# A change to a kernel

A Trainium2 kernel in raw Bass. Each change is traced through the code before it is run; then its result is given, and at the end why.

## The inputs

From the reference program:

~~~python
kernel_name = 'mk_macaron_d1_jaxref_r8_a9ba8a'
_drawn_inputs = setup_inputs
def setup_inputs(seed: int=0):
    np.random.seed(seed)
    _w = jnp.asarray
    def _L0_attn_setup():
        import jax, jax.numpy as jnp
        import numpy as np
        NUM_HEADS = 16
        key = jax.random.key(seed)
        x = jax.random.normal(key, (4, 256, 128), dtype=jnp.float32)
        return {'x': x}
    _L0_attn_in = _L0_attn_setup()
    def _L0_ffn_setup():
        import jax, jax.numpy as jnp
        import numpy as np
        D_MODEL = 128
        NUM_EXPERTS = 8
        TOP_K = 2
        B, S = (4, 256)
        key = jax.random.key(seed)
        ks = jax.random.split(key, 7)
        scale_in = 1.0 / np.sqrt(D_MODEL)
        scale_hid = 1.0 / np.sqrt(2 * D_MODEL)
        return {'x': jax.random.normal(ks[0], (B, S, D_MODEL), dtype=jnp.float32), 'Wg': jax.random.normal(ks[1], (D_MODEL, NUM_EXPERTS), dtype=jnp.float32) * scale_in, 'bg': jnp.zeros((NUM_EXPERTS,), dtype=jnp.float32), 'W1': jax.random.normal(ks[2], (NUM_EXPERTS, D_MODEL, 2 * D_MODEL), dtype=jnp.float32) * scale_in, 'b1': jnp.zeros((NUM_EXPERTS, 2 * D_MODEL), dtype=jnp.float32), 'W2': jax.random.normal(ks[3], (NUM_EXPERTS, 2 * D_MODEL, D_MODEL), dtype=jnp.float32) * scale_hid, 'b2': jnp.zeros((NUM_EXPERTS, D_MODEL), dtype=jnp.float32)}
    _L0_ffn_in = _L0_ffn_setup()
    _d = {'L0_attn_x': _L0_attn_in['x'], 'L0_ffn_Wg': _L0_ffn_in['Wg'], 'L0_ffn_bg': _L0_ffn_in['bg'], 'L0_ffn_W1': _L0_ffn_in['W1'], 'L0_ffn_b1': _L0_ffn_in['b1'], 'L0_ffn_W2': _L0_ffn_in['W2'], 'L0_ffn_b2': _L0_ffn_in['b2']}
    _x0 = _d['L0_attn_x']
    _d['L0_attn_x'] = jax.random.normal(jax.random.fold_in(jax.random.key(seed), 1), (16, 512, 128), dtype=_x0.dtype)
    del _x0
    return _d
def setup_inputs(seed=0):
    import zlib
    import numpy as np
    out = dict(_drawn_inputs(seed))
    spreads = {'L0_ffn_bg': (0.0, 0.1), 'L0_ffn_b1': (0.0, 0.1), 'L0_ffn_b2': (0.0, 0.1)}
    factors = {}
    for name, (base, spread) in spreads.items():
        noise = np.random.default_rng([zlib.crc32(name.encode()), seed]).standard_normal(out[name].shape)
        drawn = base * np.exp(spread * noise) if base else spread * noise
        out[name] = jnp.asarray(drawn.astype(out[name].dtype))
    for name, factor in factors.items():
        out[name] = (out[name] * factor).astype(out[name].dtype)
    return out
~~~

## The kernel

This version passes the check below. Parts that the changes do not touch are left out, as marked.

~~~python
from contextlib import ExitStack
import concourse.bass as bass
import numpy as np
from concourse import mybir
P = 128
S, T, D = 16, 512, 128
J = T // P
E, F = 8, 256
C = F // P
TOPK = 2
AHEAD = 2
SMALL = 4
CHUNKS = 4
PAIR = E // CHUNKS
H, HD = 16, 8
Q = 4
G = H // Q
W = P // Q
UNITS = J * 2
# ... lines 20 to 28 left out
GROUP = 0, NJOBS[0], sum(NJOBS)
WHOLE = S - NJOBS[0]
# ... lines 31 to 68 left out
def constants():
    c = np.zeros((P, NCONST), np.float32)
# ... lines 71 to 84 left out
def reached(eng, sem, value):
    if not isinstance(value, int) or value > 0:
        eng.wait_ge(sem, value)
# ... lines 88 to 115 left out
def build(nc, x_in, wg_in, bg_in, w1_rows, b1_in, w2_rows, b2_in, const_in, gates_dram, sorted_rows, tile_rows, out):
    with ExitStack() as ctx:
# ... lines 118 to 121 left out
        def sems(name, n):
            return [sem(f"{name}_{k}") for k in range(n)]
        X = sb("X", [P, S * J * D])
        weights = sb("weights", [P, E, 4, F], F32R)
        WG = sb("WG", [P, W])
        WG_last = sb("WG_last", [P, E])
        b2T = sb("b2T", [P, E])
        K = sb("K", [P, NCONST])
        ones = sb("ones", [P, P])
        ones16 = sb("ones16", [P, P], F16)
        zeros = sb("zeros", [P, D])
# ... lines 133 to 135 left out
        backward = K[:, BACKWARD:BACKWARD + E].unsqueeze(1).to_broadcast([P, J, E])
# ... lines 137 to 141 left out
        xn = sb("xn", [P, XNS, J, D])
# ... lines 143 to 163 left out
        after = sb("after", [P, J])
# ... lines 165 to 190 left out
        found = sb("found", [P, 2, TOPK, J, D])
# ... lines 192 to 198 left out
        xna = sb("xna", [P, J, D])
        summed = sb("summed", [P, D])
        b2 = summed[0:E, :]
        cent = sb("cent", [P, J, D])
# ... lines 203 to 205 left out
        equal, before, tied, ranks = [pairs[k // 2][:, k % 2 * J * E * E:(k % 2 + 1) * J * E * E].rearrange(
            "p (j e f) -> p j e f", j=J, e=E) for k in range(4)]
# ... lines 208 to 216 left out
        W1s = wide[:, 0:E * F].rearrange("p (e f) -> p e f", e=E)
        W2 = wide[:, E * F:2 * E * F].rearrange("p (e f) -> p e f", e=E)
        W1 = probs[:, 0:2, :, :].rearrange("p r o t -> p (r o t)").rearrange("p (e f) -> p e f", e=E)
        W1_last = probs[:, 2:4, :, :].rearrange("p r o t -> p (r o t)").rearrange("p (e f) -> p e f", e=E)
# ... lines 221 to 226 left out
        ps = ctx.enter_context(nc.psum_tensor("ps", [P, 8, T], F32))
# ... lines 228 to 244 left out
        def hidden_bank(m, c):
            return 2 * (score_pair(m % 2) if m < WHOLE * E else tile_pair(1, 2 - m % 2)) + c
# ... lines 247 to 252 left out
        names = """const_in b1_in w1_in_0 w1_in_1 w1_in_2 w1_in_3 w2_in_0 w2_in_1 w2_in_2 w2_in_3 small_in stored value_set set_up wg_set b2_turned b2_set
 w1_shifted w1_high w1_low w2_high w2_low
 f_mean f_rstd f_xn f_turned f_xnT f_xh f_xl f_logits f_logit_rows f_logits_turned f_lg f_before
# ... lines 256 to 265 left out
 a_turned a_operands a_scores a_probs a_mixed a_copied a_back a_recip a_normed a_added""".split()
        sm = {n: sem(n) for n in names}
# ... lines 268 to 275 left out
        w1_in = [sm["w1_in_0"], sm["w1_in_1"], sm["w1_in_2"], sm["w1_in_3"]]
# ... lines 277 to 280 left out
        def tokens(s, j=0, n=J):
            return X[:, bass.ds((s * J + j) * D, n * D)]
# ... lines 283 to 288 left out
        def tiles_stored(eng, t):
            eng.wait_ge(tile_stored[0], 16 * ((t + 1) // 2))
            eng.wait_ge(tile_stored[1], 16 * (t // 2))
        @block.sync
        def _(sp):
            def load(s, n):
                sp.dma_start(X[:, s * J * D:(s + n) * J * D].rearrange("p (s c) -> p s c", s=n), xs_in[:, s:s + n]).then_inc(x_loaded(s), 16)
            def clear_tails(y):
                sp.wait_ge(sm["g_zrow"], y + 1)
                for e in range(E):
                    at = nc.sync.value_load(zrow[0:1, y, e:e + 1], min_val=0, max_val=ROWS - 2 * T)
                    sp.dma_start(sorted_rows[y][bass.ds(at, 2 * T), :].rearrange("(p a j) d -> p a (j d)", p=P, j=1),
                                 zeros[:, :].unsqueeze(1).to_broadcast([P, 2 * J, D])).then_inc(tail_cleared[y], 16)
            def load_tile(t):
                y = tiles_of(t)
                if t in TILE0:
                    sp.wait_ge(sm["g_row"], y + 1)
                    sp.wait_ge(tail_cleared[y], 16 * E)
                    for q in range(GROUP[y], GROUP[y + 1]):
                        sp.wait_ge(sent[q % XNS], 16 * TOPK * J * (q // XNS + 1))
                    reached(sp, sm["c_added"], GROUP[y])
                reached(sp, sm["t_turned"], t - 2)
                at = nc.sync.value_load(row[0:1, y, tile_at(t):tile_at(t) + 1], min_val=0, max_val=ROWS - T)
                sp.dma_start(tile_rows_in[:, t % 3, :],
                             sorted_rows[y][bass.ds(at, T), :].rearrange("(p j) d -> p (j d)", j=J)).then_inc(tile_in[t % 3], 16)
            def store_tile(t):
                sp.wait_ge(sm["t_out"], t + 1)
                at = tile_at(t) * T
                sp.dma_start(tile_rows[tiles_of(t)][at:at + T, :].rearrange("(p j) d -> p (j d)", j=J), tile_out[:, t % 2, :]).then_inc(tile_stored[t % 2], 16)
            def store(s):
                sp.dma_start(xs_out[:, bass.ds(s, 1)],
                             tokens(s).rearrange("p (s c) -> p s c", s=1)).then_inc(sm["stored"], 16)
            def store_whole(n):
                sp.wait_ge(sm["f_added"], n + 1)
                store(seq_of(n))
            def store_sorted(q):
                sp.wait_ge(sm["c_added"], q + 1)
                store(sorted_seq(q))
            def store_gates(n):
                sp.wait_ge(sm["f_gate_rows"], n + 1)
                sp.dma_start(gates_dram[side(n)], gate_rows[:, side(n), :]).then_inc(sm["f_gates_stored"], 16)
            def spread_part(n, e):
                u = side(n)
                if e == 0:
                    sp.wait_ge(sm["f_gates_stored"], 16 * (n + 1))
                sp.dma_start(gates_on_all[u][:, e:e + AHEAD, :], gates_dram[u:u + 1, e:e + AHEAD, :].to_broadcast(
                    [P, AHEAD, T])).then_inc(gates_ahead[u] if e == 0 else gates_rest[u], 16)
            def spread_gates(n):
                store_gates(n)
                for e in range(0, E, AHEAD):
# ... lines 339 to 348 left out
            def nothing(i):
                pass
            def second_stream(i):
                if i == TILE0[1] + 11:
                    store_gates(WHOLE)
                    sp.wait_ge(sm["a_turned"], S * G)
                if TILE0[1] + 12 <= i < TILE0[1] + 12 + E // AHEAD:
                    spread_part(WHOLE, (i - TILE0[1] - 12) * AHEAD)
            def load_last(q):
                at = slice(q * PAIR, (q + 1) * PAIR)
                sp.dma_start(W1_last[:, at, :], w1_rows.rearrange("e d f -> d e f")[P - 1:P, at].to_broadcast([P, PAIR, F])).then_inc(w1_in[q], 16)
            def load_w2(q):
                at = slice(q * PAIR, (q + 1) * PAIR)
                sp.dma_start(W2[:, at, :].rearrange("p e (c d) -> p e c d", c=C),
                             w2_rows.rearrange("e (c p) d -> p e c d", c=C)[:, at]).then_inc(w2_in[q], 16)
            load(0, 1)
# ... lines 365 to 375 stand in the diff
            load_w2(1)
            load_w2(2)
            load_w2(3)
            load(2, 2)
            load(WHOLE, 1)
            store_gates(0)
            for e in range(0, E, AHEAD):
                sp.wait_ge(sm["w1_shifted"], CHUNKS if e else CHUNKS // 2)
                spread_part(0, e)
            for n in range(1, WHOLE):
                if n == 1:
                    sp.wait_ge(sm["w1_low"], CHUNKS)
                    sp.wait_ge(sm["w2_low"], CHUNKS)
                reached(sp, sm["f_scaled"], (n - 1) * E)
                spread_gates(n)
                if n < 4:
                    load(*((8, 4), (4, 3), (12, 4))[n - 1])
            sp.wait_ge(sm["set_up"], 3)
# ... lines 394 to 397 left out
            for n in range(WHOLE + 1, JOBS):
                sp.wait_ge(sm["f_scaled"], (n - 1) * E)
# ... lines 400 to 410 left out
            sp.wait_ge(sm["stored"], 16 * S)
# ... lines 412 to 428 left out
        def norm_rows_scaled(act, a, s, n, u, into, free):
# ... lines 430 to 432 left out
            for j in range(J):
                to, rows = into(tokens(s, j, 1), u, j)
                ins = nc.scalar.activation(to, rows, ACT.Identity, bias=offset[a][:, u, j:j + 1], scale=rstd[a][:, u, j:j + 1])
            ins.then_inc(sm[a + "xn"], 1)
        def each(column):
            return const(column).to_broadcast([P, J])
# ... lines 439 to 452 left out
        def ffn_turn(pe, n):
            pe.wait_ge(sm["f_xn"], n + 1)
            reached(pe, sm["f_xl"], n)
            if n == 0:
                pe.wait_ge(sm["set_up"], 2)
            if n == WHOLE:
                pe.wait_ge(sm["a_normed"], S * G // SIDES)
            elif n == WHOLE + 1:
                pe.wait_ge(sm["t_out"], TILE0[2])
            elif n > 2:
                pe.wait_ge(sm["f_added"], n - 2)
            for j in range(J):
                ins = nc.tensor.transpose(ps[:, rows_bank(n), j * P:(j + 1) * P], xnf[:, side(n), j, :], ident)
            ins.then_inc(sm["f_turned"], 1)
# ... lines 467 to 471 left out
        def ffn_logits(pe, n):
# ... lines 473 to 478 left out
            for j in range(J):
                ins = nc.tensor.matmul(ps[j * W:(j + 1) * W, TURN, 0:P], WG[:, :], xnT[:, j * P:(j + 1) * P],
                                       start=True, stop=True)
            ins.then_inc(sm["f_logits"], 1)
        def ffn_turn_logits(pe, n):
            pe.wait_ge(sm["f_logit_rows"], n + 1)
            nc.tensor.transpose(ps[:, TURN, P:2 * P], logit_rows[:, :], ident).then_inc(sm["f_logits_turned"], 1)
# ... lines 486 to 506 left out
        def ffn_hidden(pe, m):
# ... lines 508 to 513 left out
            for c in range(C):
                at = slice(c * P, (c + 1) * P)
                o = ps[:, hidden_bank(m, c), :]
# ... lines 517 to 523 left out
        def ffn_expert(pe, m):
            e = m % E
            o = ps[:, output_bank(m), :]
            if m == WHOLE * E + 1:
                pe.wait_ge(sm["t_y"], TILE0[2])
            reached(pe, sm["f_scaled"], m - 1)
            if m < E:
                pe.wait_ge(sm["w2_low"], m // PAIR + 1)
            for c in range(C):
                at = slice(c * P, (c + 1) * P)
                pe.wait_ge(sm["f_high"], m * C + c + 1)
                nc.tensor.matmul(o, weights[:, e, 2, at], high[:, third(m), c, :], start=(c == 0), stop=False)
                nc.tensor.matmul(o, weights[:, e, 3, at], high[:, third(m), c, :], start=False, stop=False)
            for c in range(C):
                at = slice(c * P, (c + 1) * P)
                pe.wait_ge(sm["f_low"], m * C + c + 1)
                ins = nc.tensor.matmul(o, weights[:, e, 2, at], low[:, third(m), c, :], start=False, stop=(c == C - 1))
            ins.then_inc(sm["f_expert"], 1)
# ... lines 542 to 566 left out
        def early_scalar(act, n, e):
            if e == 5 and early_at(n) is not None:
# ... lines 569 to 572 left out
                norm_rows_scaled(act, "r_", sorted_seq(q), q, q % 2,
                                 lambda rows, u, j: (xn[:, rows_slot(q), j, 0:D - 1], rows[:, 0:D - 1]), [])
            if e == 7 and early_at(n) is not None:
                q = early_at(n)
                act.wait_ge(sm["r_turned"], q + 1)
                act.wait_ge(sm["f_logits"], n + 3)
                nc.scalar.activation(xnT[:, :], ps[:, PREP, :], ACT.Copy).then_inc(sm["r_xnT"], 1)
            if e == 0 and early_at(n - 1) is not None:
                q = early_at(n - 1)
                act.wait_ge(sm["r_logits"], q + 1)
                reached(act, sm["r_taken"], q)
                nc.scalar.activation(rlg[:, :, :], logits_ps, ACT.Copy).then_inc(sm["r_lg"], 1)
            if e == 1 and early_at(n - 2) is not None:
                route_second(act, early_at(n - 2))
        def early_gpsimd(pool, n, e):
            if e == 3 and early_at(n) is not None:
                norm_pool(pool, "r_", early_at(n), early_at(n) % 2)
            if n < WHOLE - 1 and early_at(n - 2) is not None and e >= 4:
# ... lines 591 to 599 stand in the diff
                pe.wait_ge(sm["small_in"], 16 * SMALL)
                nc.tensor.transpose(ps[:, output_bank(0), 0:E], b2[:, :], ident[0:E, 0:E]).then_inc(sm["b2_turned"], 1)
                ffn_hidden(pe, 1)
# ... lines 603 to 629 stand in the diff
                            ffn_turn(pe, n + 2)
                        if e == 5:
                            ffn_logits(pe, n + 2)
                        if e == 6:
                            ffn_turn_logits(pe, n + 2)
                    early_tensor(pe, n, e)
                    if n == WHOLE - 2 and e == 7:
                        pe.wait_ge(sm["f_gate_rows"], WHOLE)
                        attn_means(pe, 0)
                    if n == WHOLE - 1:
                        if e == 5:
                            pe.wait_ge(sm["a_cent"], 1)
                            pe.wait_ge(sm["r_pos"], EARLY)
                            attn_turn(pe, 0)
                        if e == 6:
                            attn_scores(pe, 0)
                        if e == 7:
# ... lines 647 to 655 stand in the diff
            if q == 0:
                act.wait_ge(sm["b1_in"], 16)
            nc.scalar.activation(pair(weights, q)[:, :, 0, :], pair(W1s, q), ACT.Copy).then_inc(sm["w1_high"], 1)
        def second_half_of_w1(dve, q):
            dve.wait_ge(sm["w1_high"], q + 1)
            nc.vector.tensor_tensor(pair(weights, q)[:, :, 1, :], pair(W1s, q), pair(weights, q)[:, :, 0, :].bitcast(F32),
                                    ALU.subtract).then_inc(sm["w1_low"], 1)
        def first_half_of_w2(act, q):
            act.wait_ge(w2_in[q], 16)
            nc.scalar.activation(pair(weights, q)[:, :, 2, :], pair(W2, q), ACT.Copy).then_inc(sm["w2_high"], 1)
        def second_half_of_w2(pool, q):
            pool.wait_ge(sm["w2_high"], q + 1)
            nc.gpsimd.tensor_tensor(pair(weights, q)[:, :, 3, :], pair(W2, q), pair(weights, q)[:, :, 2, :].bitcast(F32),
                                    ALU.subtract).then_inc(sm["w2_low"], 1)
        def shift_wg(dve):
            dve.wait_ge(sm["small_in"], 16 * SMALL)
            nc.vector.tensor_tensor(WG[0:P - 1, 0:E], WG[0:P - 1, 0:E], WG_last[0:P - 1, :], ALU.subtract).then_inc(sm["wg_set"], 1)
# ... lines 673 to 675 left out
        def ffn_ranking(dve, n):
            dve.wait_ge(sm["f_lg"], n + 1)
            other = lg[:, :, :].unsqueeze(2).to_broadcast([P, J, E, E])
            own = lg[:, :, :].unsqueeze(3).to_broadcast([P, J, E, E])
# ... lines 680 to 684 left out
            nc.vector.tensor_tensor(below[:, :, :], lg[:, :, :], top[:, :].unsqueeze(2).to_broadcast([P, J, E]),
                                    ALU.subtract).then_inc(sm["f_below"], 1)
        def ffn_gating(dve, n):
# ... lines 688 to 699 left out
            nc.vector.scalar_tensor_tensor(gate[:, :, :], picked[:, :, :], 0.5,
                                           inv[:, :].unsqueeze(2).to_broadcast([P, J, E]), ALU.mult, ALU.mult).then_inc(sm["f_gate"], 1)
# ... lines 702 to 707 left out
        def ffn_norm_rows_scaled(act, n):
            norm_rows_scaled(act, "f_", seq_of(n), n, side(n), lambda rows, u, j: (xnf[:, u, j, 0:D - 1], rows[:, 0:D - 1]),
                             [("f_turned", before_on_side(n) + 1)] + ([("f_again", 1)] if n == WHOLE + 2 else []))
        def ffn_norm_rows(dve, n):
# ... lines 712 to 714 left out
            norm_rows(dve, "f_", seq_of(n), n, side(n), lambda rows, u, j: (xnf[:, u, j, 0:D - 1], rows[:, 0:D - 1]),
# ... lines 716 to 722 left out
        def ffn_vector(dve, first, last):
# ... lines 724 to 728 left out
            def halve(m):
                reached(dve, sm["f_expert"], m - 2)
                for c in range(C):
                    dve.wait_ge(sm["f_high"], m * C + c + 1)
                    nc.vector.scalar_tensor_tensor(low[:, third(m), c, :], ps[:, hidden_bank(m, c), :], 0.0,
                                                   high[:, third(m), c, :].bitcast(F32), ALU.max, ALU.subtract).then_inc(sm["f_low"], 1)
            def scale(m):
                n, e = m // E, m % E
                u = side(n)
                if e == 0:
                    if n == 0:
                        dve.wait_ge(sm["b2_set"], 1)
                    if n == WHOLE:
                        dve.wait_ge(sm["t_back"], TILE0[2])
                    dve.wait_ge(gates_ahead[u], 16 * uses(n))
                    reached(dve, sm["f_back"], before_on_side(n) + 1)
                    into = acc[:, u, :]
                else:
                    if n == WHOLE and e == 1:
                        tiles_stored(dve, TILE0[2])
                    reached(dve, sm["f_summed"], n * (E - 1) + (e - 2 if e > 2 else 0))
                    into = part[:, e % 2, :]
                if e == AHEAD:
                    dve.wait_ge(gates_rest[u], 16 * (E // AHEAD - 1) * uses(n))
                dve.wait_ge(sm["f_expert"], m + 1)
                nc.vector.scalar_tensor_tensor(into, ps[:, output_bank(m), :], b2T[:, e:e + 1], gates_on_all[u][:, e, :],
                                               ALU.add, ALU.mult).then_inc(sm["f_scaled"], 1)
# ... lines 756 to 776 stand in the diff
            for n in range(first, last):
                for e in range(E):
                    m = n * E + e
                    if m > first * E and m != 1:
                        scale(m - 1)
                    if 0 < m and m + 2 < last * E:
                        halve(m + 2)
# ... lines 784 to 799 stand in the diff
                    if n < last - 2:
                        if e == 0:
                            ffn_stats(dve, n + 2)
                        if e == 6:
                            ffn_low_rows(dve, n + 2)
                        if e == 7:
                            ffn_ranking(dve, n + 2)
                    if n == WHOLE - 2:
                        if e == 0:
                            norm_stats(dve, "a_", 0, 0, 0)
                        if e == 3:
                            attn_norm_rows(dve, 0)
                        if e == 6:
                            attn_sum(dve, 0)
                    if n == WHOLE - 1:
                        if e == 0:
# ... lines 816 to 831 left out
            scale(last * E - 1)
            if last == JOBS:
                total_up(last * E - 2)
                total_up(last * E - 1)
# ... lines 836 to 862 left out
        def ffn_weights(act, n):
            act.wait_ge(sm["f_below"], n + 1)
            reached(act, sm["f_picked"], n)
            nc.scalar.activation(weight[:, :, :], below[:, :, :], ACT.Exp).then_inc(sm["f_weight"], 1)
        def ffn_copy_gates(act, n):
            act.wait_ge(sm["f_gturned"], n + 1)
            reached(act, sm["f_gates_stored"], 16 * n)
            if n == WHOLE:
                act.wait_ge(sm["a_scores"], S * G * UNITS)
            nc.scalar.activation(gate_rows[:, side(n), :], ps[0:E, TURN, :], ACT.Copy).then_inc(sm["f_gate_rows"], 1)
        def ffn_scalar(act, first, last):
            def relu(m):
                if m in (WHOLE * E, WHOLE * E + 1):
                    act.wait_ge(sm["t_expert"], TILE0[2] - 1 + m % 2)
                reached(act, sm["f_expert"], m - 2)
                for c in range(C):
                    act.wait_ge(sm["f_hidden"], m * C + c + 1)
                    nc.scalar.activation(high[:, third(m), c, :], ps[:, hidden_bank(m, c), :], ACT.Relu).then_inc(sm["f_high"], 1)
            if first == 0:
# ... lines 882 to 903 stand in the diff
            for n in range(first, last):
                for e in range(E):
                    m = n * E + e
# ... lines 907 to 917 stand in the diff
                        ffn_copy_high(act, WHOLE + 1)
                    if m == WHOLE * E + 1:
# ... lines 920 to 926 stand in the diff
                        scale_half(act, GROUP[1] + at // TOPK, at % TOPK)
                    if n < last - 2:
                        if e == 3:
                            ffn_norm_rows_scaled(act, n + 2)
                        if e == 4:
                            ffn_copy_rows(act, n + 2)
                        if e == 5:
                            ffn_copy_high(act, n + 2)
                            ffn_copy_logits(act, n + 2)
                        if e == 6:
                            ffn_copy_turned(act, n + 2)
                    if e == (3 if n in (0, WHOLE) else 0) and n < last - 1:
                        ffn_weights(act, n + 1)
                    if n < WHOLE:
                        early_scalar(act, n, e)
        def ffn_ties(pool, n):
            pool.wait_ge(sm["f_equal"], n + 1)
            tri = K[:, TRI:TRI + E * E].unsqueeze(1).to_broadcast([P, J, E * E])
            nc.gpsimd.tensor_tensor(tied[:, :, :, :].rearrange("p j e f -> p j (e f)"),
                                    equal[:, :, :, :].rearrange("p j e f -> p j (e f)"), tri, ALU.mult).then_inc(sm["f_tied"], 1)
            pool.wait_ge(sm["f_before"], n + 1)
            pool.wait_ge(sm["f_tied"], n + 1)
            reached(pool, sm["f_rank"], n)
            nc.gpsimd.tensor_tensor(ranks[:, :, :, :], before[:, :, :, :], tied[:, :, :, :], ALU.add).then_inc(sm["f_ranks"], 1)
        def ffn_gpsimd(pool, first, last):
            def total_up(m):
                n, e = m // E, m % E
                pool.wait_ge(sm["f_scaled"], m + 1)
                reached(pool, sm["f_summed"], n * (E - 1) + e - 1)
# ... lines 956 to 969 stand in the diff
                    if (e >= 2 or (e == 0 and n > first)) and not added_by_vector(m - 1):
                        total_up(m - 1)
                    if n >= WHOLE:
                        c = sum(sum(job) for job in COLLECTS[:n - WHOLE]) + sum(COLLECTS[n - WHOLE][:e])
                        for at in range(c, c + COLLECTS[n - WHOLE][e]):
# ... lines 975 to 982 stand in the diff
                        ffn_ties(pool, n + 2)
                    if n == WHOLE - 2 and e == 1:
                        norm_pool(pool, "a_", 0, 0)
                    if n == WHOLE - 1 and e == 0:
                        attn_clear_rows(pool)
                    if n == WHOLE - 1 and e == 1:
                        attn_square_rows(pool, 0)
                    if n == WHOLE - 1 and e == 2:
                        attn_values(pool, 0)
            if last < JOBS:
                total_up(last * E - 1)
        def route_stats(dve, q):
            if q < GROUP[1]:
                dve.wait_ge(x_loaded(sorted_seq(q)), 16)
            else:
                dve.wait_ge(sm["a_added"], (sorted_seq(q) + 1) * G // SIDES)
            norm_stats(dve, "r_", sorted_seq(q), q, q % 2)
        def route_rows(dve, q):
# ... lines 1001 to 1003 left out
            norm_rows(dve, "r_", sorted_seq(q), q, q % 2, lambda rows, u, j: (xn[:, rows_slot(q), j, 0:D - 1], rows[:, 0:D - 1]),
# ... lines 1005 to 1010 left out
        def route_logits(pe, q):
            pe.wait_ge(sm["r_xnT"], q + 1)
            for j in range(J):
                ins = nc.tensor.matmul(logits_ps[:, j, :], xnT[:, j * P:(j + 1) * P], WG[:, 0:E], start=True, stop=True)
            ins.then_inc(sm["r_logits"], 1)
        def route_counts(pe, q):
# ... lines 1017 to 1020 left out
            for j in range(J):
                ins = nc.tensor.matmul(pos_ps[:, j:J, :], ones16[:, :],
                                       taken[:, u, j:j + 1, :].to_broadcast([P, J - j, E]),
                                       start=False, stop=(j == J - 1))
            ins.then_inc(sm["r_counted"], 1)
        def group_base(pe, y):
            last = GROUP[y + 1] - 1
            pe.wait_ge(sm["r_run"], last)
            nc.tensor.matmul(count_ps, ones16[:, :], taken[:, last % 2, 0, :], start=True, stop=True).then_inc(sm["g_base"], 1)
        def group_total(pe, y):
            last = GROUP[y + 1] - 1
            pe.wait_ge(sm["r_run"], last + 1)
            nc.tensor.matmul(count_ps, ones16[:, :], taken[:, 1 - last % 2, 0, :], start=True, stop=True).then_inc(sm["g_total"], 1)
# ... lines 1034 to 1095 left out
        def route_rank(dve, q, parts=range(3)):
            u = q % 2
            def column(t):
                return t[:, :].unsqueeze(2).to_broadcast([P, J, E])
# ... lines 1100 to 1131 left out
        def route_slots(dve, q):
            u = q % 2
            dve.wait_ge(sm["r_counted"], q + 1)
            start = K[:, START:START + E].unsqueeze(1).to_broadcast([P, J, E])
# ... lines 1136 to 1164 left out
        def group_tiles(dve, y):
            dve.wait_ge(sm["g_count"], y + 1)
            nc.vector.tensor_tensor(over[:, :, :], count[:, :].unsqueeze(2).to_broadcast([P, E, MOST]),
                                    K[:, STEPS:STEPS + MOST].unsqueeze(1).to_broadcast([P, E, MOST]), ALU.is_gt).then_inc(sm["g_placed"], 1)
# ... lines 1169 to 1171 left out
            nc.vector.tensor_tensor(upto[:, :, :], need[:, :].unsqueeze(1).to_broadcast([P, E, E]),
# ... lines 1173 to 1177 left out
            nc.vector.tensor_tensor(past[:, :, :], K[:, INDEX:INDEX + TILES].unsqueeze(2).to_broadcast([P, TILES, E]),
                                    ends[:, :].unsqueeze(1).to_broadcast([P, TILES, E]), ALU.is_ge).then_inc(sm["g_placed"], 1)
            dve.wait_ge(sm["g_placed"], 16 * y + 6)
            dve.wait_ge(sm["g_placed"], 16 * y + 4)
            nc.vector.tensor_tensor(jump[:, :, :], past[:, :, :], skip[:, :].unsqueeze(1).to_broadcast([P, TILES, E]),
# ... lines 1183 to 1196 left out
        def group_homes(dve, y, step):
# ... lines 1198 to 1201 left out
            if step == 0:
                nc.vector.tensor_tensor(beyond, slots.unsqueeze(2).to_broadcast([P, n, E - 1]),
                                        K[:, START + 1:START + E].unsqueeze(1).to_broadcast([P, n, E - 1]), ALU.is_ge).then_inc(sm["g_placed"], 1)
            if step == 1:
                dve.wait_ge(sm["g_placed"], 16 * y + 13)
                nc.vector.tensor_tensor(beyond, beyond, skip[:, 0:E - 1].unsqueeze(1).to_broadcast([P, n, E - 1]),
# ... lines 1208 to 1228 left out
        def scale_half(act, q, k):
# ... lines 1230 to 1234 left out
            for j in range(J):
                ins = nc.scalar.activation(found[:, u, k, j, :], found[:, u, k, j, :], ACT.Copy, scale=gates[:, q, k, j:j + 1])
# ... lines 1237 to 1244 left out
        def vector_stream(dve, a, b, before_slot):
# ... lines 1246 to 1249 left out
            def halve(t):
                reached(dve, sm["t_expert"], t - 1)
                for c in range(C):
                    dve.wait_ge(sm["t_high"], t * C + c + 1)
                    nc.vector.scalar_tensor_tensor(low[:, t % 2, c, :], ps[:, tile_bank(t, c), :], 0.0,
                                                   high[:, t % 2, c, :].bitcast(F32), ALU.max, ALU.subtract).then_inc(sm["t_low"], 1)
# ... lines 1256 to 1261 left out
            for i in stream(a, b):
# ... lines 1263 to 1267 left out
                if in_stream(i + 1, a, b):
                    halve(i + 1)
# ... lines 1270 to 1273 left out
        def scalar_stream(act, a, b, at_slot):
# ... lines 1275 to 1286 left out
            def relu(t):
                reached(act, sm["t_expert"], t - 1)
                for c in range(C):
                    act.wait_ge(sm["t_hidden"], t * C + c + 1)
                    nc.scalar.activation(high[:, t % 2, c, :], ps[:, tile_bank(t, c), :], ACT.Relu).then_inc(sm["t_high"], 1)
# ... lines 1292 to 1298 left out
            for i in stream(a, b):
# ... lines 1300 to 1304 left out
                if in_stream(i + 1, a, b):
                    relu(i + 1)
# ... lines 1307 to 1331 left out
        def attn_means(pe, s):
            pe.wait_ge(sm["a_summed"], s + 1)
            nc.tensor.matmul(ps[:, MISC, 0:D], ones[:, :], summed[:, :], start=True, stop=True).then_inc(sm["a_means"], 1)
# ... lines 1335 to 1447 left out
        def attn_centre(dve, s):
# ... lines 1449 to 1451 left out
            nc.vector.scalar_tensor_tensor(cent[:, :, :], xna[:, :, :], CENTRED,
                                           ps[:, MISC, 0:D].unsqueeze(1).to_broadcast([P, J, D]),
# ... lines 1454 to 1456 left out
        def attn_high_rows(dve, s):
            twice = heads.unsqueeze(2).to_broadcast([P, J * H, 2, HD])
# ... lines 1459 to 1485 left out
        def attn_finish(dve, m):
# ... lines 1487 to 1495 left out
            for sd in range(SIDES):
                at = sd * (HD + 1)
                ins = nc.vector.tensor_tensor(normed[:, sd, :, :], back[:, :, at:at + HD],
                                              recip[:, sd, :].unsqueeze(2).to_broadcast([P, J * Q, HD]), ALU.mult)
# ... lines 1500 to 1558 left out
        def attn_scalar(act, a, b):
            for n in range(a * UNITS, b * UNITS):
# ... lines 1561 to 1569 left out
                nc.scalar.activation(ring[ring_at(n)], ps[:, score_banks(n), :], ACT.Exp, scale=SCORE).then_inc(sm["a_probs"], 1)
# ... lines 1571 to 1592 left out
        def attn_gpsimd(pool, s, half):
# ... lines 1594 to 1598 left out
            first = s * G * UNITS
            for i in range(8 * half, 8 * half + 8):
# ... lines 1601 to 1610 left out
                if s in RUSH:
                    if half == 0:
                        pool.wait_ge(sm["a_probs"], first + LAST_SENDS[i])
                        send(pool, earlier, i)
                elif earlier is not None and i % 2 == 0:
                    pool.wait_ge(sm["a_probs"], first + PACE[i])
                    send(pool, earlier, i // 2)
                if q == 0 and i in (0, 1, 2, 3, 5, 7, 9, 11):
                    pool.wait_ge(sm["a_probs"], first + PACE[i])
                    collect(pool, 0, i if i < 4 else i // 2 + 2)
                if 0 < q < NJOBS[0] and i % 2 == 1 and i < 12:
                    pool.wait_ge(sm["a_probs"], first + PACE[i])
                    collect(pool, q, i // 2 + 2)
                if 0 <= q < NJOBS[0] - 1 and i in (13, 15):
                    pool.wait_ge(sm["a_probs"], first + PACE[i])
                    collect(pool, q + 1, i // 2 - 6)
        @block.gpsimd
        def _(pool):
            nc.gpsimd.memset(WG[:, :], 0.0).then_inc(sm["set_up"], 1)
            nc.gpsimd.memset(xn[:, :, :, D - 1:D], 1.0).then_inc(sm["set_up"], 1)
            nc.gpsimd.memset(ones[:, :], 1.0)
            nc.gpsimd.memset(ones16[:, :], 1.0)
            nc.gpsimd.memset(zeros[:, :], 0.0).then_inc(sm["set_up"], 1)
# ... lines 1634 to 1645 left out
            ffn_ties(pool, WHOLE)
            ffn_gpsimd(pool, WHOLE, JOBS)
        @block.tensor
        def _(pe):
# ... lines 1650 to 1657 left out
            def second_stream(i):
# ... lines 1659 to 1662 left out
                if i == TILE0[1] + 4:
                    ffn_turn(pe, WHOLE)
                if i == TILE0[1] + 5:
                    ffn_logits(pe, WHOLE)
                if i == TILE0[1] + 6:
                    ffn_turn_logits(pe, WHOLE)
# ... lines 1669 to 1684 left out
        def _(act):
            def nothing(i):
                pass
            def second_stream(i):
                if i == TILE0[1] + 4:
                    ffn_copy_rows(act, WHOLE)
                if i == TILE0[1] + 5:
                    ffn_copy_logits(act, WHOLE)
                if i == TILE0[1] + 6:
                    ffn_copy_turned(act, WHOLE)
                if i == TILE0[1] + 8:
                    ffn_weights(act, WHOLE)
                if i == TILE0[1] + 11:
                    ffn_copy_gates(act, WHOLE)
                if i == TILE0[2] - 2:
                    ffn_copy_high(act, WHOLE)
            act.dma_start(K[:, :], const_in).then_inc(sm["const_in"], 16)
            for q in range(CHUNKS):
                at = slice(q * PAIR, (q + 1) * PAIR)
# ... lines 1704 to 1709 stand in the diff
            attn_scalar(act, PAUSE, S * G)
            scalar_stream(act, TILE0[1], TILE0[2], second_stream)
            ffn_scalar(act, WHOLE, JOBS)
            scale_half(act, SORTED - 1, 0)
            scale_half(act, SORTED - 1, 1)
        @block.vector
        def _(dve):
            def first_stream(i):
                if i == -1:
                    attn_copy(dve, PAUSE // SIDES - 1)
                if i == 0:
                    attn_finish(dve, PAUSE // SIDES - 1)
                if 3 <= i < 7:
                    group_homes(dve, 0, i - 3)
                if i == 7:
                    group_start(dve, 1)
# ... lines 1726 to 1757 left out
def kernel(**inputs):
# ... lines 1759 to 1765 left out
    out = nc.dram_tensor("out", (S, T, D), F32, kind="ExternalOutput").ap()
    gates_dram = nc.dram_tensor("gates", (2, E, T), F32, kind="Internal").ap()
    sorted_rows = [nc.dram_tensor(f"sorted_{y}", (ROWS, D), F32, kind="Internal").ap() for y in range(2)]
    tile_rows = [nc.dram_tensor(f"tiles_{y}", ((TILE0[y + 1] - TILE0[y]) * T, D), F32, kind="Internal").ap() for y in range(2)]
    build(nc, *args, gates_dram, sorted_rows, tile_rows, out)
    return run(nc, [arrays], core_ids=[0]).results[0]["out"]
~~~

## The check

Each version is built for the chip and then run in the instruction-level simulator with its race detector on. The run must end, and the outputs must be finite and agree with the reference within bounds. A version can fail by a data race, a semaphore race, a deadlock, NaN or inf, wrong values, a read of memory that it has not written, or a refusal by the build. The simulator fills memory that was never written with NaN and refuses most reads of bytes that still belong to an earlier tile.

## Change 1, to the kernel above

~~~diff
--- before.py
+++ after.py
@@ -365,11 +365,10 @@
             load_last(0)
             sp.wait_ge(sm["set_up"], 1)
             sp.dma_start(WG[0:P - 1, 0:E], wg_in[0:P - 1, :]).then_inc(sm["small_in"], 16)
-            sp.dma_start(WG_last[:, :], wg_in[P - 1:P, :].to_broadcast([P, E])).then_inc(sm["small_in"], 16)
+            sp.dma_start(WG[P - 1:P, 0:E], bg_in.rearrange("(a e) -> a e", a=1)).then_inc(sm["small_in"], 16)
+            load_w2(0)
+            load_last(1)
             sp.dma_start(b2[:, :], b2_in).then_inc(sm["small_in"], 16)
-            sp.dma_start(WG[P - 1:P, 0:E], bg_in.rearrange("(a e) -> a e", a=1)).then_inc(sm["small_in"], 16)
-            load_last(1)
-            load_w2(0)
             load_last(2)
             load(1, 1)
             load_last(3)
@@ -591,9 +590,15 @@
                 send(pool, early_at(n - 2), e - 4)
             if n < WHOLE and early_at(n - 3) is not None and e < 4:
                 send(pool, early_at(n - 3), e + 4)
+        def keep_warm(pe, times):
+            for _ in range(times):
+                nc.tensor.matmul(ps[:, hidden_bank(0, 0), 0:D], ones[:, :], zeros[:, :], start=True, stop=True)
         def ffn_tensor(pe, first, last):
             if first == 0:
+                pe.wait_ge(sm["set_up"], 3)
+                keep_warm(pe, 12)
                 ffn_turn(pe, 0)
+                keep_warm(pe, 2)
                 ffn_logits(pe, 0)
                 ffn_turn_logits(pe, 0)
                 ffn_hidden(pe, 0)
@@ -603,27 +608,30 @@
             for n in range(first, last):
                 for e in range(E):
                     m = n * E + e
+                    if m == 0:
+                        pe.wait_ge(sm["b2_set"], 1)
+                        ffn_expert(pe, 0)
                     if m + 2 < last * E:
                         ffn_hidden(pe, m + 2)
+                    if m == 2:
+                        ffn_turn(pe, 1)
+                    if m == 3:
+                        ffn_turn_logits(pe, 1)
                     if m == WHOLE * E:
                         ffn_turn(pe, WHOLE + 1)
                     if m == WHOLE * E + 1:
                         ffn_logits(pe, WHOLE + 1)
                     if m == 0:
-                        pe.wait_ge(sm["b2_set"], 1)
                         ffn_turn_gates(pe, 0)
+                    if m != 0:
+                        ffn_expert(pe, m)
                     if m == 2:
                         ffn_logits(pe, 1)
-                    ffn_expert(pe, m)
-                    if m == 1:
-                        ffn_turn(pe, 1)
-                    if m == 2:
-                        ffn_turn_logits(pe, 1)
                     if m == WHOLE * E + 1:
                         ffn_turn_logits(pe, WHOLE + 1)
                     if e == 2 and n > first:
                         ffn_back(pe, n - 1)
-                    if e == (AHEAD + 2 if n in (0, WHOLE) else AHEAD + 1) and n < last - 1:
+                    if e == (AHEAD + 3 if n == 0 else AHEAD + 2 if n == WHOLE else AHEAD + 1) and n < last - 1:
                         ffn_turn_gates(pe, n + 1)
                     if n < last - 2:
                         if e == 4:
@@ -647,9 +655,9 @@
                             attn_scores(pe, 1)
         def pair(whole, q):
             return whole[:, q * PAIR:(q + 1) * PAIR]
-        def shift_w1(dve, q):
-            dve.wait_ge(w1_in[q], 2 * 16)
-            nc.vector.tensor_tensor(pair(W1s, q)[0:P - 1], pair(W1, q)[0:P - 1], pair(W1_last, q)[0:P - 1],
+        def shift_w1(eng, unit, q):
+            eng.wait_ge(w1_in[q], 2 * 16)
+            unit.tensor_tensor(pair(W1s, q)[0:P - 1], pair(W1, q)[0:P - 1], pair(W1_last, q)[0:P - 1],
                                     ALU.subtract).then_inc(sm["w1_shifted"], 1)
         def first_half_of_w1(act, q):
             act.wait_ge(sm["w1_shifted"], q + 1)
@@ -756,21 +764,19 @@
             if first == 0:
                 ffn_stats(dve, 0)
                 ffn_norm_rows(dve, 0)
-                shift_w1(dve, 0)
+                shift_w1(dve, nc.vector, 0)
+                shift_wg(dve)
                 second_half_of_w1(dve, 0)
                 ffn_low_rows(dve, 0)
-                shift_wg(dve)
-                shift_w1(dve, 1)
+                shift_w1(dve, nc.vector, 1)
                 ffn_ranking(dve, 0)
+                halve(0)
                 second_half_of_w1(dve, 1)
                 ffn_gating(dve, 0)
-                halve(0)
                 halve(1)
                 ffn_stats(dve, 1)
-                shift_w1(dve, 2)
                 halve(2)
                 second_half_of_w1(dve, 2)
-                shift_w1(dve, 3)
             else:
                 halve(first * E)
                 halve(first * E + 1)
@@ -784,16 +790,17 @@
                     if e >= 3 and added_by_vector(m - 2):
                         total_up(m - 2)
                     if m == 1:
+                        scale(0)
+                        second_half_of_w1(dve, 3)
+                    if m == 2:
                         ffn_low_rows(dve, 1)
-                        second_half_of_w1(dve, 3)
-                        scale(0)
-                    if m == 2:
+                    if m == 3:
                         ffn_ranking(dve, 1)
                     if m == WHOLE * E:
                         ffn_low_rows(dve, WHOLE + 1)
                     if m == WHOLE * E + 2:
                         ffn_ranking(dve, WHOLE + 1)
-                    if e == (3 if n in (0, WHOLE) else 1) and n < last - 1:
+                    if e == (4 if n == 0 else 3 if n == WHOLE else 1) and n < last - 1:
                         ffn_gating(dve, n + 1)
                     if e == 3 and n > first:
                         ffn_add(dve, n - 1)
@@ -882,22 +889,20 @@
                 first_half_of_w1(act, 0)
                 ffn_copy_rows(act, 0)
                 ffn_copy_high(act, 0)
+                first_half_of_w2(act, 0)
                 ffn_copy_logits(act, 0)
                 ffn_copy_turned(act, 0)
                 first_half_of_w1(act, 1)
-                first_half_of_w2(act, 0)
-                ffn_weights(act, 0)
                 relu(0)
                 act.wait_ge(sm["b2_turned"], 1)
                 nc.scalar.activation(b2T[:, :], ps[:, output_bank(0), 0:E], ACT.Copy).then_inc(sm["b2_set"], 1)
+                ffn_weights(act, 0)
                 relu(1)
                 first_half_of_w2(act, 1)
+                first_half_of_w1(act, 2)
                 relu(2)
                 ffn_copy_gates(act, 0)
-                first_half_of_w1(act, 2)
                 first_half_of_w2(act, 2)
-                ffn_norm_rows_scaled(act, 1)
-                first_half_of_w2(act, 3)
             else:
                 relu(first * E)
                 relu(first * E + 1)
@@ -907,11 +912,14 @@
                     if 0 < m and m + 2 < last * E:
                         relu(m + 2)
                     if m == 1:
+                        ffn_norm_rows_scaled(act, 1)
+                        first_half_of_w1(act, 3)
+                        first_half_of_w2(act, 3)
+                    if m == 2:
                         ffn_copy_rows(act, 1)
                         ffn_copy_high(act, 1)
-                        first_half_of_w1(act, 3)
-                    if m == 2:
                         ffn_copy_logits(act, 1)
+                    if m == 3:
                         ffn_copy_turned(act, 1)
                     if m == WHOLE * E:
                         ffn_copy_rows(act, WHOLE + 1)
@@ -920,7 +928,7 @@
                         ffn_copy_logits(act, WHOLE + 1)
                     if m == WHOLE * E + 2:
                         ffn_copy_turned(act, WHOLE + 1)
-                    if e == (AHEAD + 2 if n in (0, WHOLE) else AHEAD + 1) and n < last - 1:
+                    if e == (AHEAD + 3 if n == 0 else AHEAD + 2 if n == WHOLE else AHEAD + 1) and n < last - 1:
                         ffn_copy_gates(act, n + 1)
                     if (n - WHOLE, e) in ADDED:
                         at = ADDED[n - WHOLE, e]
@@ -956,14 +964,14 @@
                 nc.gpsimd.tensor_tensor(acc[:, side(n), :], acc[:, side(n), :], part[:, e % 2, :], ALU.add).then_inc(sm["f_summed"], 1)
             if first == 0:
                 norm_pool(pool, "f_", 0, side(0))
+                second_half_of_w2(pool, 0)
                 ffn_ties(pool, 0)
-                second_half_of_w2(pool, 0)
+                shift_w1(pool, nc.gpsimd, 2)
+                second_half_of_w2(pool, 1)
+                shift_w1(pool, nc.gpsimd, 3)
                 norm_pool(pool, "f_", 1, side(1))
-                pool.wait_ge(sm["f_xn"], 2)
-                for q in range(1, CHUNKS):
-                    second_half_of_w2(pool, q)
-            if first == 0:
-                ffn_ties(pool, 1)
+                second_half_of_w2(pool, 2)
+                second_half_of_w2(pool, 3)
             for n in range(first, last):
                 for e in range(E):
                     m = n * E + e
@@ -975,8 +983,8 @@
                             collect(pool, GROUP[1] + at // (TOPK * J), at % (TOPK * J))
                     if n < WHOLE:
                         early_gpsimd(pool, n, e)
-                    if m == WHOLE * E + 2:
-                        ffn_ties(pool, WHOLE + 1)
+                    if m in (3, WHOLE * E + 2):
+                        ffn_ties(pool, n + 1)
                     if n < last - 2 and e == 1:
                         norm_pool(pool, "f_", n + 2, side(n + 2))
                     if n < last - 2 and e == 7:
@@ -1704,6 +1712,8 @@
                 act.dma_start(W1[:, at, :], w1_rows.rearrange("e d f -> d e f")[:, at]).then_inc(w1_in[q], 16)
                 if q == 0:
                     act.dma_start(W1s[P - 1:P, :, :], b1_in.rearrange("(a e) f -> a e f", a=1)).then_inc(sm["b1_in"], 16)
+            act.wait_ge(sm["set_up"], 1)
+            act.dma_start(WG_last[:, :], wg_in[P - 1:P, :].to_broadcast([P, E])).then_inc(sm["small_in"], 16)
             ffn_scalar(act, 0, WHOLE)
             attn_scalar(act, 0, PAUSE)
             scalar_stream(act, 0, TILE0[1], nothing)
~~~

### Trace

**1. Hunks in order.**
- SP prologue: `WG_last` load leaves SP, the `bg` row moves up, and `load_w2(0)` moves before `load_last(1)` (`small_in`, `w2_in[0]`, `w1_in[1]`).
- `keep_warm`: PE writes `ps[:, hidden_bank(0, 0), 0:D]` from `ones` and `zeros`, behind `set_up` >= 3.
- PE loop: `ffn_expert(0)` comes first. Turn, logits and logit turn of job 1 move to m=2, 2 and 3, and `ffn_turn_gates(1)` to m=5.
- `shift_w1` takes an engine. Chunks 0 and 1 stay on DVE, 2 and 3 go to Pool (`w1_shifted`).
- DVE prologue and loop: `shift_wg` and `halve(0)` earlier, `scale(0)` before `second_half_of_w1(3)`, job 1 ranking at m=3, gating at m=4.
- ACT prologue and loop: reordered halves, relus, weights; job 1 rows at m=1 and 2, turned logits at m=3, gates at m=5.
- Pool: order changed, the `f_xn` >= 2 wait removed, `ffn_ties(1)` at m=3.
- ACT DMA: `WG_last` after `set_up` >= 1.

**2. `small_in`.** All printed waits are for `16 * SMALL` = 64. Increments: `WG[0:P-1]`, the `WG[P-1]` row and `b2` on SP, `WG_last` on ACT, so 4 x 16 = 64. Only the full count is awaited, so the queue split cannot satisfy a wait early. The `WG` memset raises `set_up` to 1, and SP waits on that before both `WG` DMAs. ACT issues its DMAs before any compute wait except `set_up` >= 1 ahead of `WG_last`; SP reaches its loads with only `set_up` in front. Nothing cyclic there.

**3. Do `keep_warm`'s operands exist?** Pool writes WG (1), the xn column (2), `ones` and `ones16` (no increment), then `zeros` (3). The Trainium skill's GPSIMD page says each core starts the next instruction after its own share, and an instruction completes when all eight cores are done. Completion of `zeros` therefore implies each core finished its `ones` share. The operands are [128,128] fp32 and the output is 128 columns, 512 bytes of one bank: legal.

**4. Can `keep_warm` destroy live PSUM?** The first twelve precede everything. The last two come after `ffn_turn(0)`, whose result is in `rows_bank(0)`. `hidden_bank(0,0)` is `2 * score_pair(0)`. The definition of `rows_bank` is left out. Where job 1 is turned, hidden results of both parities are in flight, and steady turns carry only `f_xn`, `f_xl` and `f_added` waits, so the rows bank looks separate from the hidden banks. `ffn_hidden(0)` later overwrites the warm bank on PE, and MATMULs complete in program order. No printed line shows an overlap.

**5. Does `w1_shifted` mix increments?** Two engines now raise it. ACT waits q+1 for chunk q; SP waits 2 and then 4 before writing `gates_on_all[side(0)]`. If Pool's chunk 2 could finish before DVE's chunk 1, value 2 would be ambiguous. Pool runs `ffn_ties(pool, 0)` before `shift_w1(pool, nc.gpsimd, 2)`, and it waits `f_equal` >= 1. That comes from `ffn_ranking(dve, 0)`, issued after `shift_w1(dve, nc.vector, 1)` on the strict-FIFO DVE. The order is 0, 1, 2, 3, closed by `pool.wait_ge(sm["f_equal"], n + 1)`.

**6. Shift operands on Pool.** All are SBUF fp32 over partitions 0 to 126; Pool touches no PSUM. `w1_in[q]` still gets 16 from ACT's load and 16 from `load_last`. Row 127 arrives by the `b1_in` DMA, awaited by ACT at q=0. DVE's `second_half_of_w1(2)` waits `w1_high` >= 3, behind ACT, which is behind Pool.

**7. Deadlock walk, prologue.**
- ACT: w1(0) needs `w1_shifted` 1; rows and high follow PE's turn; w2(0) needs a load; logits and turned; w1(1) needs 2; relu(0), b2T, weights(0), relu(1), w2(1), w1(2), relu(2), gates(0), w2(2).
- DVE: shift 0, `wg_set`, low half 0, low rows 0, shift 1, ranking(0), halve(0), low half 1, gating(0), halve(1), stats(1), halve(2), low half 2.
- Pool: w2(0), ties(0), shift 2, w2(1), shift 3, norm 1, w2(2), w2(3).

ranking(0) needs `f_lg`, which ACT gives before w1(1). gating(0) needs weights(0), after relu(0), which needs hidden(0) with chunk 0 only, and ties(0), already enabled. w1(2) needs Pool's shift 2, behind ties(0) only. PE's expert(0) needs `b2_set`, `w2_low` 1, `f_high` 2 and `f_low` 2, all produced without hidden(2). relu(2) then follows hidden(2), and gates(0) follow gating(0). No cycle.

**8. Loop trips 1 to 5.**
- m=1: PE hidden(3), expert(1). ACT relu(3), then norm rows 1, which needs Pool norm 1, fed by stats(1); then w1(3), needing Pool shift 3 behind w2(1). DVE halve(3), scale(0), low half 3.
- m=2: PE hidden(4) with chunk 2, turn(1) on `f_xn` 2, expert(2) on `f_scaled` 1 (scale(0) supplied it), logits(1). DVE scale(1), halve(4), low rows 1 after ACT's high copy.
- m=3: PE turns logits 1, ACT copies, DVE ranks, Pool ties(1) waits `f_equal` 2. ACT's weights(1) comes after its own copy.
- m=4: DVE gating(1).
- m=5: PE gates turn then logits(2); ACT gates copy then logits copy. The pairs agree. `ffn_copy_gates(1)` wants `f_gates_stored` 16, from `store_gates(0)`.

**9. Does `scale(0)` count correctly?** The loop skips `m != 1`, and the m==1 block calls it once. Value m of `f_scaled` still means scale(m-1). `ffn_ties` runs for 0, 1 (m=3), then n+2 at e==7: each once. `m in (3, WHOLE*E+2)` gives jobs 1 and WHOLE+1.

**10. Removed `f_xn` >= 2 wait.** It stood between norm_pool(1) and the W2 halves. Those read `W2` and slot 2 and write slot 3, none of which the job 1 norm writes by a printed name. Pool's next norm on job 1's side is job 3, fed by `ffn_stats(3)` on DVE at m=8. ACT read job 1's factors at m=1, before relu(4), whose `f_high` DVE's halve(4) awaited. That reuse stays ordered.

**11. PSUM shares.** expert(0) overwrites the b2 transpose in `output_bank(0)` only after `b2_set`. `ffn_logits(1)` now follows expert(2); steady trips also put expert(5) between turn and logits, so no added exposure of the rows bank appears. `TURN` for gates(0) is awaited in lines left out (473 to 478). ACT copies gates(0) before logits(1) in its own order.

**12. Aliases moved across.** Ties(0) precedes the write of `W1s` chunk 2. `W1s` row 127 is filled early for all experts, so `equal` and `tied` cannot lie there in the passing code. Whether `acc` touches `W1s` is in lines left out; `scale(0)` now precedes the last read of chunk 3, an open point.

**13. Weighing.** No fault followed from the printed lines. The riskiest access is the two-engine `w1_shifted`, closed by the `f_equal` wait in `ffn_ties`; the hidden `rows_bank` and `acc` placements leave residual risk. The forecast is a pass.

Verdict before the run: it passes the check (chance of passing: 82 in 100).

### Result

The version passed the check. It also gave the right result on a Trainium2 chip.

## Why change 1 passed

A near version failed with a data race:

~~~text
PsumBankConflict: PSUM bank conflict (core 0): PE WRITE(ps) and the earlier Activation READ(ps) both use PSUM bank 2, partitions 0-31, and nothing orders them: the earlier instruction is Activation instruction #18 and engine PE is only synchronized with Activation instructions through #15.
Prior Instruction I-11643 : ACT Activation wait:S[b2_turned]>=1 out=[dt.float32@b2T_set:[[8, 128], [1, 8]]] in=[dt.float32@ps_set+1024:[[4096, 128], [1, 8]], 0, 1, 0] func=ActivationFunctionType.Copy  update:S[b2_set]++1
[cut]
~~~

From that version to this one:

~~~diff
--- before.py
+++ after.py
@@ -610,4 +610,5 @@
                     m = n * E + e
                     if m == 0:
+                        pe.wait_ge(sm["b2_set"], 1)
                         ffn_expert(pe, 0)
                     if m + 2 < last * E:
@@ -622,5 +623,4 @@
                         ffn_logits(pe, WHOLE + 1)
                     if m == 0:
-                        pe.wait_ge(sm["b2_set"], 1)
                         ffn_turn_gates(pe, 0)
                     if m != 0:
@@ -895,7 +895,7 @@
                 first_half_of_w1(act, 1)
                 relu(0)
-                ffn_weights(act, 0)
                 act.wait_ge(sm["b2_turned"], 1)
                 nc.scalar.activation(b2T[:, :], ps[:, output_bank(0), 0:E], ACT.Copy).then_inc(sm["b2_set"], 1)
+                ffn_weights(act, 0)
                 relu(1)
                 first_half_of_w2(act, 1)
~~~

The tightest place is the bank shared by the b2 transpose and the first expert output. PE writes the transpose to `ps[:, output_bank(0), 0:E]`, ACT copies it to `b2T` and raises `b2_set`, and `ffn_expert(0)` then overwrites `output_bank(0)`. The change issues `ffn_expert(pe, 0)` before `ffn_hidden(pe, 2)`. Directly in front of it stands `pe.wait_ge(sm["b2_set"], 1)`, so the ACT read is complete first.

The near version had that wait only after `ffn_expert(pe, 0)`. Its other waits that concern ACT cover `relu(0)` through `f_high` up to 2, while the b2 copy came after `relu(0)` and `ffn_weights(act, 0)`. The message agrees: PE is synchronized through Activation #15, the reader is #18, and `ps_set+1024` is 2 x 512 fp32 columns, bank 2. The PE instruction is not named; it is likely expert 0's first matmul.

The rule comes from the message and from the Trainium skill's PSUM page: two engines on one bank and quadrant must be ordered. The passing kernel before the change had the same `b2_set` wait ahead of `ffn_expert(pe, m)` at m=0. Moving `ffn_weights(act, 0)` behind the copy raises `b2_set` sooner; the wait alone supplies the order. The wait without that move was not run.

The trace in hindsight. Step 11 closes the deciding place: expert(0) overwrites the b2 transpose "only after b2_set"; step 7 lists the same wait. One clause of step 7 is inexact: Pool's shift 2 is not behind `ties(0)` only, since `second_half_of_w2(pool, 0)` also stands in front of it. That does no harm, because ACT raises `w2_high` to 1 before `first_half_of_w1(act, 1)`. Step 13 ranks the two-engine `w1_shifted` as riskiest, whereas the near version broke on the b2 bank; the `f_equal` wait still closes `w1_shifted`. Steps 4, 11 and 12 rested on left-out lines: `rows_bank`, the waits of `ffn_logits`, and where `acc` lies. Step 10 also took the pairing of `side(n)` from unprinted lines, and step 5 the place of the `f_equal` increment. The pass in the simulator, with its race detector on, and the right result on the chip show no conflict from any of these.

To carry over. When a matmul group is moved earlier into a PSUM bank that another engine still reads, check that the wait that covers that read (here `b2_set`) moves in front of it; a wait on an earlier instruction of the reader's engine does not cover the read.
